# A change to a kernel

A Trainium2 kernel in raw Bass for eight cores. Each change is traced through the code before it is run; then its result is given, and at the end why.

## The inputs

From the reference program:

~~~python
kernel_name = 'mk_adj_preln_d4_adj_r2_ec4d1a'
~~~

The reference program's inputs, by name, type and shape, before any split over the cores:

~~~text
x: float32 [8, 1024, 128]
adj: int32 [8, 1024, 1024]
nodemask: float32 [8, 1024]
L0_gnn_weight: float32 [3, 128, 128]
L0_gnn_w_ih: float32 [384, 128]
L0_gnn_w_hh: float32 [384, 128]
L0_gnn_b_ih: float32 [384]
L0_gnn_b_hh: float32 [384]
L1_gnn_Wq: float32 [128, 128]
L1_gnn_Wk: float32 [128, 128]
L1_gnn_Wv: float32 [128, 128]
L1_gnn_Wo: float32 [128, 128]
L1_gnn_bo: float32 [128]
L2_gnn_W: float32 [128, 128]
L2_gnn_a: float32 [256, 1]
L3_gnn_W: float32 [128, 128]
L3_gnn_a: float32 [256, 1]
~~~

## The kernel

This version passes the check below. Parts that the changes do not touch are left out, as marked.

~~~python
from contextlib import ExitStack
from itertools import zip_longest
import concourse.bass as bass
from concourse import mybir
F32, BF16, F16, I32 = mybir.dt.float32, mybir.dt.bfloat16, mybir.dt.float16, mybir.dt.int32
ACT = mybir.ActivationFunctionType
ALU = mybir.AluOpType
P = 128
G, N, D = 8, 1024, 128
T = N // P
HALF = N // 2
TH = T // 2
LAYERS = 3
HEADS, HD = 8, 16
PAIRS = HEADS // 2
SLOT = 32
# ... lines 17 to 19 left out
ROWS = HD * len(Q_BLOCKS)
TOPS = 2
GROUP = P // 2
REST = HD * 2 * (PAIRS - 1)
TOP_UNIT = 64.0
LOW_TOP = -float(2 ** 21)
UNITS = 2 * PAIRS
ROW_BANKS, SCORE_BANKS = 3, 4
LAG = T // 2
UNIT_STEPS = T * PAIRS + LAG
AHEAD = 6
# ... lines 31 to 33 left out
LOWEST = -3.0e38
LOW_F2 = -float(2 ** 70)
YBUFS, GBUFS = 8, 4
STEPS = 2 * T
RELUS_AHEAD = 4
# ... lines 39 to 47 stand in the diff
STAGES = T
H_SCALE = float(2 ** 12)
PROBS = 16
OW = 132
GRU_COLS = {"ident": P, "wih_t": 3 * D, "w0_t": LAYERS * D, "whh_t": 3 * D, "bih": 3, "bhh": 3}
LATE_COLS = {"gat_wt": 2 * D, "gat_a": 4, "gat_arep": 4 * P, "wq": P + REST, "wk": P + REST, "wv": D, "wo": D,
# ... lines 54 to 59 left out
def build(nc, x, adj, adj_t, nodemask, gru_pack, late_pack, gat_w, out):
    with ExitStack() as ctx:
# ... lines 62 to 65 left out
        gru_s = sb("gru_s", [P, sum(GRU_COLS.values())])
        late_s = sb("late_s", [P, sum(LATE_COLS.values())])
        ident_s, wih_s, w0t_s, whh_s, bih_s, bhh_s = columns_of(gru_s, GRU_COLS)
        w0t_s = w0t_s.rearrange("p (l d) -> p l d", l=LAYERS)
        gwt_s, ga_s, garep_s, wq_s, wk_s, wv_s, wo_s, wo_last_s, bo_s, slotsum_s, rowparts_s = columns_of(late_s, LATE_COLS)
# ... lines 71 to 73 left out
        wo_last_s = wo_last_s.rearrange("p (b d) -> p b d", b=2)
# ... lines 75 to 79 left out
        identb_s = sb("identb_s", [P, P], BF16)
        minus_s = sb("minus_s", [PARTS, P], BF16)
        alone_col = sb("alone_col", [P, T], BF16)
# ... lines 83 to 109 left out
        xs = sb("xs", [P, T, D])
# ... lines 111 to 123 left out
        vp = sb("vp", [P, T, HEADS, SLOT])
        rowmax = sb("rowmax", [P, 2, PAIRS, 2 * T])
# ... lines 126 to 128 left out
        pvs = stage[:, 2:4, :].rearrange("p a (b n) -> p (a b) n", b=2).bitcast(F32)
        rl = stage[:, 4, 0:HALF].bitcast(F32)
        first_hi = stage[:, 5, :].bitcast(F16).rearrange("p (i n) -> p i n", i=4)
        rcp = sb("rcp", [P, 4 * TH])
        ctxn = stage[:, 0:2, :].rearrange("p a (b n) -> p (a b) n", b=2).bitcast(F32)
# ... lines 134 to 138 left out
        psum = ctx.enter_context(nc.psum_tensor("banks", [P, 8, HALF], F32))
        halves = (slice(0, HALF), slice(HALF, N))
        quarters = (slice(0, HALF // 2), slice(HALF // 2, HALF))
# ... lines 142 to 146 left out
        result = ctxn[:, 0:2, :].rearrange("p a n -> p (a n)")
        aggT, rT, zT, tT, nT, wT, zhT = (workn[:, k, :] for k in range(1, 8))
        hs = workn[:, 5, :]
        ctx_all = xn[:, :, :].rearrange("p t d -> p (t d)")
        squares = q_rows[:, PAIRS - 1, 0:4 * (P + REST)].bitcast(F32).rearrange("p (k c) -> p k c", k=2)
# ... lines 152 to 154 left out
        gy, gp = work[:, 0:YBUFS, :], work[:, YBUFS:YBUFS + GBUFS, :]
        gup, gexp = work[:, 12:14, :], work[:, 14:16, :]
        gw_sum = k_rows[:, 2:4, :].bitcast(F32)
        bank_a, bank_b = ((0, 1), (2, 3)), ((2, 3), (0, 1))
# ... lines 159 to 165 stand in the diff
        def last_in_bank(u):
            return max((m for m in BANK_STEPS if m < u and score_bank(m) == score_bank(u)), default=None)
        def less_top_bank(k, half):
            return (wh_banks[k][2], f2_bank[0])[half]
        def sums(k, half):
            b = (bank_b, bank_a)[half][k][0]
# ... lines 172 to 178 left out
        names = ("chain var_ready rstd_ready norm_ready turned hT_ready "
                 "hs_ready hnat_ready hi_ready lo_ready agg_ready aggT_ready hn_ready r_ready "
                 "n_ready z_ready rT_ready zT_ready wT_ready t_ready nT_ready h_ready back_ready "
                 "rowsq_ready sumsq_psum sumsq_saved bounded grow_ready product_ready shrink_ready weights_grown units_in "
                 "first_ready first_hi_ready rows0_ready proj_ready part1_ready rest_ready part2_ready rows_in maxpart_ready maxrow_ready rowmax_done "
                 "later_low later_rows hsum_ready crossed_in lone_psum lone_ready vsum_psum vsum_saved vsum_cut vsum_in "
# ... lines 185 to 191 stand in the diff
        max_in = [sem(f"max_in{u}") for u in range(UNITS)]
        def row_uses(unit):
            hp, half = divmod(unit, 2)
            return [("row", unit, hp, half * TH + i, a, h) for i in range(TH) for a in range(2) for h in range(2)]
        lead_uses = row_uses(0) + [("max", 0)] + row_uses(1)[:AHEAD]
        step_uses = row_uses(1)[AHEAD:]
        for unit in range(2, UNITS):
            rows = row_uses(unit)
# ... lines 200 to 206 stand in the diff
        def score_at(n):
            return ROW_BANKS + n % SCORE_BANKS
        def streams(step):
            at = [(half, *divmod(step - half * LAG, T)) for half in range(2)]
            return [(half, hp, kt) for half, hp, kt in at if step >= half * LAG and hp < PAIRS]
        jobs = [(step, half, hp, kt, a) for step in range(UNIT_STEPS) for a in (0, 1) for half, hp, kt in streams(step)]
        first_job = [sum(1 for j in jobs if j[0] < step) for step in range(UNIT_STEPS + 1)]
        def unit_ends(step):
            return [2 * hp + half for half, hp, kt in streams(step) if kt == T - 1]
# ... lines 216 to 222 left out
        def rows_of(eng, keys, part):
            blocks, src, dst = ((Q_BLOCKS, qp, q_rows), (K_BLOCKS, kp, k_rows))[keys]
            eng.wait_ge(S[("part1_ready", "part2_ready")[part]], 2 * (keys + 1))
            for n, p in enumerate(blocks):
                if p == part:
                    for a in range(2):
                        eng.dma_start(dst[a * GROUP + n * HD:a * GROUP + (n + 1) * HD, 1:PAIRS, :],
                                      src[a * REST // 2:(a + 1) * REST // 2, part, :]).then_inc(S["rows_in"], 16)
        @block.sync
        def _(sp):
            sp.dma_start(xs[:, :, :], x).then_inc(x_in, 16)
# ... lines 234 to 243 left out
            sp.dma_start(mask_s[:, :], nodemask).then_inc(S["mask_in"], 16)
# ... lines 245 to 249 left out
            for a in range(2):
                for hp in range(1, PAIRS):
                    sp.dma_start(k_rows[a * GROUP + ROWS:a * GROUP + ROWS + TOPS, hp, :], top_units[:, :]).then_inc(S["units_in"], 16)
            def contexts(hp):
                sp.wait_ge(S["divided"], hp + 1)
                for j in range(4):
                    row = (2 * hp + j % 2) * HD
                    sp.dma_start(ctx_all[row:row + HD, halves[j // 2]], ctxn[SLOT * j:SLOT * j + HD, hp, :]).then_inc(S["ctx_in"], 16)
# ... lines 258 to 274 left out
            for h in range(2):
                sp.wait_ge(S["result_ready"], h + 1)
# ... lines 277 to 280 left out
        def _(pool):
# ... lines 282 to 288 left out
            pool.memset(qp[:, 0, 0:HALF], 1.0).then_inc(filled_s, 1)
# ... lines 290 to 317 left out
            pool.tensor_scalar(product[:], grow[:, 0:1], grow[:, 1:2], HD ** 0.5, ALU.mult, ALU.mult).then_inc(S["product_ready"], 1)
# ... lines 319 to 345 left out
        def _(dve):
            v = nc.vector
            links = [0]
            def link(ins):
                links[0] += 1
                ins.then_inc(S["chain"], 1)
                dve.wait_ge(S["chain"], links[0])
# ... lines 353 to 362 left out
            def normalise_steps(h, summed=False):
                ts = range(h * TH, (h + 1) * TH)
                c = slice(h * TH, (h + 1) * TH)
                mark, before = chain()
                if not summed:
                    for t in ts:
                        last = v.bn_stats(stats[:, t, :], xs[:, t, :])
                    mark(last)
                    yield
                    before()
                for t in ts:
                    last = v.bn_aggr(mv[:, t, :], stats[:, t, :])
                mark(last)
                yield
                before()
                v.tensor_scalar(var[:, c], mv[:, c, 1], EPS, None, ALU.add).then_inc(S["var_ready"], 1)
                norms[0] += 1
                n = norms[0]
                yield
                dve.wait_ge(S["rstd_ready"], n)
                for t in ts:
                    v.tensor_scalar(xn[:, t, :], xs[:, t, :], mv[:, t, 0:1], rstd[:, t:t + 1],
                                    ALU.subtract, ALU.mult).then_inc(S["norm_ready"], 1)
            def normalise(*hs, summed=False):
                for _ in zip_longest(*(normalise_steps(h, summed) for h in hs)):
                    pass
            def flat(tiles, h):
                return tiles[:, h * TH:(h + 1) * TH, :].rearrange("p t d -> p (t d)")
            dve.wait_ge(x_in, 16)
            normalise(0, 1)
            for h in range(2):
                dve.wait_ge(S["norm_ready"], TH * (h + 1))
                v.tensor_scalar(hs[:, halves[h]], flat(xn, h), 0.0, H_SCALE, ALU.max, ALU.mult).then_inc(S["hs_ready"], 1)
            dve.wait_ge(gru_in, 16 * len(gru_loads))
            v.tensor_tensor(brz_s[:], bih_s[:], bhh_s[:], ALU.add).then_inc(consts_ready, 1)
            dve.wait_ge(consts_ready, 1)
            v.tensor_scalar(nbz_s[:], brz_s[:, 1:2], -1.0, None, ALU.mult).then_inc(consts_ready, 1)
# ... lines 400 to 412 left out
            v.tensor_copy(identb_s[:], ident_s[:]).then_inc(consts_ready, 1)
            v.tensor_copy(identh_s[:], ident_s[:]).then_inc(consts_ready, 1)
            v.tensor_scalar(minus_ident[:], ident_s[:], -1.0, None, ALU.mult).then_inc(consts_ready, 1)
            for l in range(LAYERS):
                for h in range(2):
                    c = halves[h]
                    if l:
                        dve.wait_ge(S["hi_ready"], 2 * l + h + 1)
                        v.scalar_tensor_tensor(out=h_lo[:, c], in0=psum[:, h, :], scalar=H_SCALE, in1=h_hi[:, c],
                                               op0=ALU.mult, op1=ALU.subtract).then_inc(S["lo_ready"], 1)
                if l == 1:
# ... lines 424 to 428 left out
                    v.tensor_scalar(minus_lows[:], ident_s[:], qmask_s, None, ALU.mult).then_inc(consts_ready, 1)
                for h in range(2):
# ... lines 431 to 436 left out
                    v.tensor_tensor(tT[:, c], psum[:, 2 + h, :], tT[:, c], ALU.add).then_inc(S["t_ready"], 1)
# ... lines 438 to 441 left out
                    link(v.tensor_tensor(tT[:, c], nT[:, c], wT[:, c], ALU.mult))
                    v.tensor_tensor(hT[:, c], tT[:, c], zhT[:, c], ALU.add).then_inc(S["h_ready"], 1)
            for h in range(2):
                dve.wait_ge(S["back_ready"], h + 1)
                link(v.tensor_tensor(flat(xs, h), psum[:, h, :], flat(xs, h), ALU.add))
            normalise(0, 1)
            for i, (keys, h, bank) in enumerate(FIRST_ROWS):
                dve.wait_ge(S["first_hi_ready"], i + 1)
                v.scalar_tensor_tensor(out=(q_rows, k_rows)[keys][:, 0, halves[h]], in0=first_hi[:, i, :], scalar=(qmask_s, kmask_s)[keys],
                                       in1=psum[:, bank, :], op0=ALU.mult, op1=ALU.add).then_inc(S["rows0_ready"], 1)
            for t in range(T):
                dve.wait_ge(stage_used[t], 1)
            def empty(use):
                n, kind = slot_at[use], use[0]
                bank = slot_bank(n)
                dve.wait_ge(S["slot_ready"], n + 1)
                if kind == "row":
                    _, unit, hp, t, a, h = use
                    if n >= 2:
                        dve.wait_ge(S["slot_free"], n - 1)
                    v.tensor_tensor_reduce(junk[:, n % 2, 0:HALF], psum[:, bank, :], noedge[:, t, halves[h]], 1.0, LOWEST,
                                           ALU.add, ALU.max, rowmax[:, h, hp, a * T + t:a * T + t + 1]
                                           ).then_inc(S["slot_free"], 1)
                elif kind == "max":
                    unit = use[1]
                    if unit >= 2:
                        dve.wait_ge(max_in[unit - 2], 16 * 2)
                    v.tensor_copy(maxrow[:, unit % 2, :], psum[0:2 * TOPS * TH, bank, :].bitcast(F16)[:, 0:P]
                                  ).then_inc(S["slot_free"], 1)
                    dve.wait_ge(S["slot_free"], n + 1)
                    dve.sem_inc(S["maxrow_ready"], 1)
                elif kind == "sum":
                    hp = use[1]
                    if hp:
                        dve.wait_ge(S["slot_free"], slot_at[("sum", hp - 1)] + 1)
                    link(v.reciprocal(rl[:], psum[:, bank, :]))
# ... lines 478 to 505 stand in the diff
                tops = [rowmax[:, h, hp, :].rearrange("p (a t) -> p a t", a=2)[:, :, half * TH:(half + 1) * TH] for h in range(2)]
                rest = maxrest[:, unit % 2, :].rearrange("p (a t) -> p a t", a=2)
                parts = maxpart[:, unit % 2, :].rearrange("p (a c t) -> p a c t", a=2, c=TOPS)
                dve.wait_ge(S["slot_free"], slot_at[("row", unit, hp, half * TH + TH - 1, 1, 1)] + 1)
                link(v.scalar_tensor_tensor(out=rest, in0=tops[0], scalar=LOW_TOP, in1=tops[1], op0=ALU.max, op1=ALU.max))
                link(v.tensor_scalar(parts[:, :, 0, :], rest, 1.0 / TOP_UNIT, None, ALU.mult))
# ... lines 512 to 518 stand in the diff
                    v.reciprocal(shrink[:], product[:]).then_inc(S["shrink_ready"], 1)
                empty(use)
                if use[0] == "row" and use[1] >= 1 and use[3:] == ((use[1] % 2) * TH + TH - 1, 1, 1):
                    cut_maxima(use[1])
            dve.wait_ge(S["slot_free"], slot_at[("row", 1, 0, T - 1, 1, 1)] + 1)
            link(v.tensor_tensor(gm[:], rowmax[:, 0, 0, 0:T], rowmax[:, 1, 0, 0:T], ALU.max))
# ... lines 525 to 532 stand in the diff
                half_maxima[0] += 1
                if n >= 2:
                    dve.wait_ge(S["rowmax_done"], n - 1)
                v.tensor_tensor_reduce(junk[:, n % 2, 0:HALF], psum[:, f2_bank[h], :], noedge[:, t, halves[h]], 1.0, LOW_F2,
                                       ALU.add, ALU.max, mf2h[:, h, t:t + 1]).then_inc(S["rowmax_done"], 1)
            for k in range(2):
                def row_maxima(t):
                    for h in range(2):
                        half_maximum(t, h)
                def maxima(half):
                    c = slice(half * TH, (half + 1) * TH)
                    part = [top_parts[:, c, p] for p in range(PARTS)]
                    dve.wait_ge(S["rowmax_done"], 2 * T * k + (FIRSTS[k] + TH, 2 * T)[half])
                    link(v.tensor_tensor(mf2[:, c], mf2h[:, 0, c], mf2h[:, 1, c], ALU.max))
                    dve.wait_ge(S["fcol_saved"], WH_BANKS * (k + 1))
                    v.tensor_scalar(gm[:, c], mf2[:, c], SLOPE, None, ALU.mult).then_inc(S["small"], 1)
                    link(v.scalar_tensor_tensor(out=gx[:, c], in0=mf2[:, c], scalar=1.0 - SLOPE, in1=fcol[:, c, 0],
                                                op0=ALU.mult, op1=ALU.add))
                    dve.wait_ge(S["small"], 2 * k + half + 1)
                    link(v.scalar_tensor_tensor(out=gx[:, c], in0=gx[:, c], scalar=0.0, in1=gm[:, c], op0=ALU.max, op1=ALU.add))
                    link(v.tensor_copy(part[0], gx[:, c]))
                    link(v.tensor_tensor(gx[:, c], gx[:, c], part[0], ALU.subtract))
                    link(v.tensor_copy(part[1], gx[:, c]))
                    v.tensor_tensor(part[2], gx[:, c], part[1], ALU.subtract).then_inc(S["top_ready"], 1)
                def exponent(u):
                    y = gy[:, u % YBUFS, :]
                    if u in ROW_STEPS:
                        dve.wait_ge(S["wsum_ready"], k * len(ROW_STEPS) + ROW_STEPS.index(u) + 1)
                        dve.wait_ge(S["rowrelu_ready"], k * len(ROW_STEPS) + ROW_STEPS.index(u) + 1)
                        v.tensor_tensor(y, gw_sum[:, ROW_STEPS.index(u) % 2, :], y, ALU.add).then_inc(S["arg_ready"], 1)
# ... lines 563 to 565 left out
                    v.scalar_tensor_tensor(out=y, in0=psum[:, score_bank(u), :], scalar=fcol[:, u % T, 2:3], in1=y,
                                           op0=ALU.add, op1=ALU.add).then_inc(S["arg_ready"], 1)
                def masked_row(u):
# ... lines 569 to 572 left out
                    v.scalar_tensor_tensor(out=gw_sum[:, ROW_STEPS.index(u) % 2, :], in0=noedge_t[:, t, halves[half]],
                                           scalar=fcol[:, t, 2:3], in1=psum[:, less_top_bank(k, half), :],
                                           op0=ALU.add, op1=ALU.add).then_inc(S["wsum_ready"], 1)
                def epilogue_steps(half):
                    c = slice(half * TH, (half + 1) * TH)
                    o = sums(k, half)
                    mark, before = chain()
                    dve.wait_ge(S["gpv_step"], k * STEPS + (half + 1) * T)
                    mark(v.reciprocal(rinv[:, c].rearrange("p (b t) -> p b t", b=2), o[:, :, :, D]))
                    yield
                    before()
                    if k == 0:
                        dve.wait_ge(S["mask_in"], 16)
                        mark(v.tensor_tensor(rinv[:, c], rinv[:, c], mask_s[:, c], ALU.mult))
                        yield
                        before()
                    for b in range(2):
                        last = v.tensor_tensor(gup[:, half, b * 2 * D:(b + 1) * 2 * D].rearrange("p (t d) -> p t d", t=2),
                                               o[:, b, :, 0:D], rinv[:, half * TH + 2 * b:half * TH + 2 * b + 2, None].to_broadcast([P, 2, D]),
                                               ALU.mult)
                    last.then_inc(S["gout_ready"], 1)
                    yield
                    dve.wait_ge(S["gout_ready"], 2 * k + half + 1)
                    x_h = flat(xs, half)
                    if k == 0:
                        dve.wait_ge(S["less_one"], half + 1)
                        mark(v.scalar_tensor_tensor(out=x_h, in0=gup[:, half, :], scalar=0.0, in1=x_h, op0=ALU.max, op1=ALU.add))
                        yield
                        before()
                        dve.wait_ge(S["elu_out"], half + 1)
                        mark(v.scalar_tensor_tensor(out=x_h, in0=gexp[:, half, :], scalar=1.0, in1=x_h, op0=ALU.min, op1=ALU.add))
                        yield
                        before()
# ... lines 606 to 615 stand in the diff
                maxima(0)
                for h in range(FIRSTS[k] - TH, 2):
                    half_maximum(TH, h)
                first_half = epilogue_steps(0)
                for u in range(STEPS):
# ... lines 621 to 625 left out
                    elif u == 4:
                        maxima(1)
                    elif u == T + 4:
                        for _ in range(3 if k == 0 else 2):
                            next(first_half, None)
                    elif u in (T + 5, T + 6):
                        next(first_half, None)
                for _ in first_half:
                    pass
                next_norm = normalise_steps(0) if k == 0 else iter(())
                for _ in range(NORM_FIRST):
                    next(next_norm, None)
# ... lines 638 to 653 stand in the diff
            def turn_in(k, banks=(0, 1), hs=(0, 1)):
                for h in hs:
                    act.wait_ge(S["turned"], 2 * k + h + 1)
                    a.activation(hT[:, h * HALF:(h + 1) * HALF], psum[:, banks[h], :], ACT.Relu).then_inc(S["hT_ready"], 1)
# ... lines 658 to 660 left out
            turn_in(0)
# ... lines 662 to 684 left out
            for k in range(2):
                a.activation(warep_s[:, k, 0, :], psum[:, 6 + k, 0:P], ACT.Copy, scale=1.0 - SLOPE).then_inc(S["gfold_ready"], 1)
                a.copy(warep_s[:, k, 1, :], psum[:, 6 + k, P:2 * P]).then_inc(S["gfold_ready"], 1)
                a.activation(gw_s[:, k, D:D + 2], psum[:, 6 + k, 2 * P:2 * P + 2], ACT.Copy, scale=1.0 - SLOPE
                             ).then_inc(S["gfold_ready"], 1)
                a.activation(gw_s[:, k, D + 2:D + 3], psum[:, 6 + k, 2 * P + 1:2 * P + 2], ACT.Copy, scale=SLOPE
                             ).then_inc(S["gfold_ready"], 1)
# ... lines 692 to 722 left out
            for h in range(2):
                a.activation(workn[:, h, 0:HALF], hT[:, halves[h]], ACT.Copy, accum_out=hsum[:, h:h + 1]).then_inc(S["hsum_ready"], 1)
# ... lines 725 to 729 left out
            def save(unit):
                hp, half = divmod(unit, 2)
                rows = slice(half * GROUP, (half + 1) * GROUP)
                act.wait_ge(S["pv_done"], hp * T + half * LAG + T)
                a.copy(pvs[rows, hp, :], psum[rows, 7, :]).then_inc(S["pair_saved"], 1)
            a.activation(exp_first[:], nbz_s[:], ACT.Exp)
            act.wait_ge(S["shrink_ready"], 1)
            for n, (step, half, hp, kt, _) in enumerate(jobs):
                if step >= 2 and n == first_job[step]:
                    for unit in unit_ends(step - 2):
                        save(unit)
                act.wait_ge(S["score_ready"], n + 1)
                if n >= PROBS:
# ... lines 743 to 748 stand in the diff
                def projected(b):
                    tiles = slice(b * PER_BANK, min((b + 1) * PER_BANK, T))
                    n = tiles.stop - tiles.start
                    return tiles, psum[:, wh_banks[k][b], 0:n * WEXT].rearrange("p (t c) -> p t c", c=WEXT)
# ... lines 753 to 765 left out
                    a.activation(gy[:, u % YBUFS, :], f1row[:, halves[u // T]], ACT.Relu, bias=fcol[:, u % T, 1:2]
                                 ).then_inc(S["relu_ready"], 1)
                def top_rows(half):
                    act.wait_ge(S["top_psum"], 2 * k + half + 1)
# ... lines 770 to 776 stand in the diff
                        f1_row(h)
                else:
                    f1_row(0)
                    columns(0)
                    states(0)
                    turn_in(3, bank_a[1], (1,))
# ... lines 783 to 796 left out
                for u in range(STEPS):
                    act.wait_ge(S["arg_ready"], k * STEPS + u + 1)
                    if u >= GBUFS:
                        act.wait_ge(S["gpv_step"], k * STEPS + u - GBUFS + 1)
# ... lines 801 to 805 left out
                    if k == 0 and u == T + 5:
                        act.wait_ge(S["gout_ready"], 1)
                        a.activation(gexp[:, 0, :], gup[:, 0, :], ACT.Exp).then_inc(S["elu_out"], 1)
                if k == 0:
                    turn_in(3, bank_a[1], (0,))
                    act.wait_ge(S["gout_ready"], 2)
                    a.activation(gexp[:, 1, :], gup[:, 1, :], ACT.Exp).then_inc(S["elu_out"], 1)
        @block.tensor
        def _(pe):
            mm = nc.tensor.matmul
            def keep_warm(n, bank, source=edge01[:, 0, :]):
                for _ in range(n):
                    mm(psum[:, bank, :], source[:, 0:P], source[:, 0:HALF], start=True, stop=True)
            def turn_out(k, banks=(0, 1), hs=(0, 1)):
                for h in hs:
                    for t in range(TH):
                        pe.wait_ge(S["norm_ready"], k * T + h * TH + t + 1)
                        last = nc.tensor.transpose(psum[:, banks[h], t * P:(t + 1) * P], xn[:, h * TH + t, :], ident_s[:])
                    last.then_inc(S["turned"], 1)
# ... lines 825 to 852 left out
            def input_gates(l, h):
                c = halves[h]
                pe.wait_ge(S["lo_ready"], 2 * l + h + 1)
                mm(psum[:, h, :], whh_s[:, 2 * D:3 * D], hT[:, c], start=True, stop=True).then_inc(S["hn_ready"], 1)
                pe.wait_ge(S["aggT_ready"], 2 * l + h + 1)
                mm(psum[:, 4 + h, :], wfold_s[:, l, 0:D], aggT[:, c], start=False, stop=True).then_inc(S["r_ready"], 1)
                mm(psum[:, 2 + h, :], wfold_s[:, l, 2 * D:3 * D], aggT[:, c], start=True, stop=True).then_inc(S["n_ready"], 1)
                mm(psum[:, 6 + h, :], wfold_s[:, l, D:2 * D], aggT[:, c], start=False, stop=True).then_inc(S["z_ready"], 1)
# ... lines 861 to 883 left out
            mm(psum[:, 4, 0:2], ones_s[:], rowsq[:], start=True, stop=True).then_inc(S["sumsq_psum"], 1)
            def lone_rows(h):
                for t in range(T):
                    pe.wait_ge(noedge_t_ready, t + 1)
                    last = mm(psum[0:PARTS, 5 - h, :], ones_b[:], noedge_t[:, t, halves[h]], start=(t == 0), stop=(t == T - 1))
# ... lines 889 to 894 left out
            for k in range(2):
                mm(psum[:, 6 + k, 0:2 * P], gwt_s[:, k, :], garep_s[:, k, :, :].rearrange("p c n -> p (c n)"), start=True, stop=True)
                last = mm(psum[:, 6 + k, 2 * P:2 * P + 2], gwt_s[:, k, :], ga_s[:, k, :], start=True, stop=True)
# ... lines 898 to 900 left out
            keep_warm(WARM_QKV, 2)
            turn_out(1)
            def slots_free(n):
                before = [m for m in range(n) if slot_bank(m) == slot_bank(n)]
                if before:
                    pe.wait_ge(S["slot_free"], before[-1] + 1)
            def row_product(use):
                _, unit, hp, t, a, h = use
                rows = slice(a * GROUP, a * GROUP + ROWS)
                return mm(psum[:, slot_bank(slot_at[use]), :], q_rows[rows, hp, t * P:(t + 1) * P],
                          k_rows[rows, hp, halves[h]], start=True, stop=True)
            def fill(use):
                n, kind = slot_at[use], use[0]
                bank = slot_bank(n)
                slots_free(n)
                if kind == "row":
                    last = row_product(use)
                elif kind == "max":
                    pe.wait_ge(S["maxpart_ready"], use[1] + 1)
                    last = nc.tensor.transpose(psum[0:2 * TOPS * TH, bank, :].bitcast(F16)[:, 0:P],
                                               maxpart[:, use[1] % 2, :], identh_s[:])
                elif kind == "sum":
# ... lines 923 to 957 stand in the diff
                              wv_s[:], start=True, stop=True)
                last.then_inc(S["v_psum"], 1)
            def mask(n):
                _, half, hp, kt, a = jobs[n]
                if n >= SCORE_BANKS:
                    pe.wait_ge(S["prob_ready"], n - SCORE_BANKS + 1)
                for r in range(2):
                    rows, cols = slice(r * GROUP, (r + 1) * GROUP), slice((r ^ half) * GROUP, ((r ^ half) + 1) * GROUP)
                    edges = (noedge_t[rows, kt, halves[0]], crossed[rows, kt, :])[half]
                    mm(psum[cols, score_at(n), :], identb_s[rows, rows], edges, start=True, stop=False, skip_group_check=True)
            def score(n):
                _, half, hp, kt, a = jobs[n]
                rows = slice(a * GROUP, a * GROUP + ROWS + TOPS)
                mm(psum[:, score_at(n), :], k_rows[rows, hp, kt * P:(kt + 1) * P], q_rows[rows, hp, halves[half]],
                   start=False, stop=True, skip_group_check=True).then_inc(S["score_ready"], 1)
            def context(step):
                pe.wait_ge(S["prob_ready"], first_job[step + 1])
                if step == 0:
                    pe.wait_ge(S["vsum_in"], 16)
                ns = range(first_job[step], first_job[step + 1])
                for n in ns:
                    _, half, hp, kt, a = jobs[n]
                    if kt == 0:
                        if hp:
                            pe.wait_ge(S["pair_saved"], 2 * hp + half - 1)
                        j = 2 * half + a
                        mm(psum[SLOT * j:SLOT * (j + 1), 7, :], vsum_rows[:, 2 * hp + a, :], lone[:, halves[half]],
                           start=True, stop=False, skip_group_check=True)
                for n in ns:
                    _, half, hp, kt, a = jobs[n]
                    j = 2 * half + a
                    last = mm(psum[SLOT * j:SLOT * (j + 1), 7, :], vp[:, kt, 2 * hp + a, :], work[:, n % PROBS, :],
                              start=False, stop=(kt == T - 1), skip_group_check=True)
                last.then_inc(S["pv_done"], 1)
            pe.wait_ge(S["weights_grown"], 2)
            for i, (keys, h, bank) in enumerate(FIRST_ROWS):
                pe.wait_ge(S["hT_ready"], 2 + h + 1)
                mm(psum[:, bank, :], w_rows[keys][:, 0:P], hT[:, halves[h]], start=True, stop=True).then_inc(S["first_ready"], 1)
            pe.wait_ge(S["lone_ready"], 2)
            pe.wait_ge(S["gfold_ready"], 2 * 4)
# ... lines 998 to 1008 left out
            def project_rest(keys, h):
                if keys:
                    pe.wait_ge(S["v_ready"], 1)
                mm(psum[0:REST, rest_bank[keys][h], :], w_rows[keys][:, P:P + REST], hT[:, halves[h]], start=True, stop=False,
                   skip_group_check=True).then_inc(S["proj_ready"], 1)
            def rest_low(keys):
                for h in range(2):
                    pe.wait_ge(S["part1_ready"], 2 * keys + h + 1)
                    mm(psum[0:REST, rest_bank[keys][h], :], minus_ident[0:REST, 0:REST], (qp, kp)[keys][0:REST, 0, halves[h]],
                       start=False, stop=True, skip_group_check=True).then_inc(S["rest_ready"], 1)
# ... lines 1019 to 1024 left out
            rows = iter(lead_uses)
# ... lines 1026 to 1051 left out
            for _ in range(AHEAD - ROW_BANKS):
                keep_warm(WARM_AHEAD, 7)
                next_rows(1)
            keep_warm(WARM_SCORES, 7)
            todo = step_uses[:last_max] + [("turn",)] + step_uses[last_max:]
            for step in range(UNIT_STEPS):
                for half, hp, kt in streams(step):
# ... lines 1059 to 1062 left out
                ns = list(range(first_job[step], first_job[step + 1]))
                for turn in range(2):
                    rows = []
                    while todo and len(rows) < 2:
                        if todo[0][0] == "sum" and step < T * todo[0][1] + LAG + T + 2:
                            break
                        use = todo.pop(0)
                        if use[0] == "turn":
                            break
                        if use[0] == "row":
                            rows.append(use)
                        else:
                            fill(use)
                            if use[0] == "sum":
                                break
                    a = 1 - rows[0][4] if rows else turn
                    now = [n for n in ns if jobs[n][4] == a]
                    if not todo and len(ns) == 2:
                        now = ns if turn == 0 else []
                    if rows and rows[0] == row_uses(2)[0]:
                        pe.wait_ge(S["rows_in"], 16 * ROW_LOADS)
                        pe.wait_ge(S["units_in"], 16 * 2 * (PAIRS - 1))
                    for n in now:
                        mask(n)
                    for i in range(2):
                        if i < len(rows):
                            slots_free(slot_at[rows[i]])
# ... lines 1090 to 1104 stand in the diff
                    return mm(psum[:, bank, :], minus_s[0:rows.shape[0], :], rows, start=False, stop=True, skip_group_check=True)
                def columns_of(f, bank, h):
                    return mm(psum[:, bank, :], warep_s[:, k, f, :], hT[:, halves[h]], start=True, stop=(f == 1), skip_group_check=True)
                def f2_of(h):
                    pe.wait_ge(S["hT_ready"], 2 * (2 + k) + h + 1)
                    columns_of(1, f2_bank[h], h).then_inc(S["f2_ready"], 1)
# ... lines 1111 to 1114 left out
                def states_of(ts):
                    for t in ts:
                        b = wh_banks[k][t // PER_BANK]
                        last = mm(psum[:, b, t % PER_BANK * WEXT:(t % PER_BANK + 1) * WEXT], hT[:, t * P:(t + 1) * P],
                                  gw_s[:, k, :], start=True, stop=True)
# ... lines 1120 to 1128 stand in the diff
                else:
                    pe.wait_ge(S["arg_ready"], k * STEPS)
                    turn_out(2 + k, a_banks, (0,))
                    f2_of(0)
                    f1_of(0)
                    pe.wait_ge(S["gout_ready"], 2 * k)
                    states_of(tiles_of(0))
                    keep_warm(WARM_HALF, f1_bank[1])
                    turn_out(2 + k, a_banks, (1,))
                    f2_of(1)
# ... lines 1139 to 1141 left out
                def gat_scores(u):
# ... lines 1143 to 1146 left out
                    elif b in f2_bank:
                        pe.wait_ge(S["rowmax_done"], 2 * (k + 1) * T)
                    mm(psum[:, b, :], identb_s[:], noedge_t[:, t, halves[half]], start=True, stop=False, skip_group_check=True)
# ... lines 1150 to 1154 left out
                    if u in (1, T):
                        if half:
                            pe.wait_ge(S["rowmax_done"], 2 * (k + 1) * T)
                        mm(psum[:, less_top_bank(k, half), :], minus_s[:], top_row[:, halves[half]], start=True, stop=True
                           ).then_inc(S["lesstop_psum"], 1)
                def continue_rows():
                    pe.wait_ge(S["wh_ready"], WH_BANKS * (k + 1))
                    keep_warm(WARM_ROWS, wh_banks[k][2])
# ... lines 1163 to 1169 left out
                pe.wait_ge(S["rowmax_done"], 2 * k * T + FIRSTS[k] + TH)
# ... lines 1171 to 1175 left out
                for u in range(STEPS):
# ... lines 1177 to 1184 left out
                    if u == T:
                        pe.wait_ge(S["wsum_ready"], k * len(ROW_STEPS) + sum(m < T for m in ROW_STEPS))
# ... lines 1187 to 1190 left out
                    last.then_inc(S["gpv_step"], 1)
# ... lines 1192 to 1241 left out
        for core in range(G):
# ... lines 1243 to 1249 left out
~~~

## The check

Each version is built for the chip and then run in the instruction-level simulator with its race detector on. The run must end, and the outputs must be finite and agree with the reference within bounds. A version can fail by a data race, a semaphore race, a deadlock, NaN or inf, wrong values, a read of memory that it has not written, or a refusal by the build. The simulator fills memory that was never written with NaN and refuses most reads of bytes that still belong to an earlier tile.

## Change 1, to the kernel above

~~~diff
--- before.py
+++ after.py
@@ -39,9 +39,9 @@
 TOP_AT = 5
 ROW_STEPS = (9, 11, 13, 15)
 BANK_STEPS = tuple(u for u in range(STEPS) if u not in ROW_STEPS)
-FIRSTS = (TH, TH + 1)
+FIRSTS = (TH + 1, TH + 1)
 NORM_FIRST = 3
-WARM_START, WARM_FOLD, WARM_QKV, WARM_TOPS, WARM_AHEAD, WARM_SCORES, WARM_NORM, WARM_HALF = 21, 13, 7, 8, 2, 3, 20, 5
+WARM_START, WARM_FOLD, WARM_QKV, WARM_TOPS, WARM_AHEAD, WARM_SCORES, WARM_NORM, WARM_HALF = 21, 13, 7, 8, 2, 3, 6, 5
 WARM_MAXIMA, WARM_ROWS = ((2, 2), (4, 4)), 4
 WEXT = D + 3
 PER_BANK = 3
@@ -159,7 +159,7 @@
         wh_banks = tuple((b[0], b[1], a[0]) for a, b in zip(bank_a, bank_b))
         WH_BANKS = len(wh_banks[0])
         f1_bank, f2_bank = (4, 7), (5, 6)
-        last_sums, spread = 7, (4, 5, 6, 7)
+        wo_bank, sums_bank, spread = (0, 3), 2, ((1, 1), (4, 7))
         def score_bank(u):
             n = BANK_STEPS.index(u)
             return (4, 7)[n % 2] if u < T else (4, 7, 6)[n % 3]
@@ -185,7 +185,7 @@
                  "slot_ready slot_free v_psum v_ready score_ready prob_ready pv_done pair_saved "
                  "wh_psum wh_ready f2_ready f1_psum f1_ready fcol_saved alone_ready alone_psum alone_saved "
                  "small less_one top_ready top_psum toprow_ready lesstop_psum wsum_ready rowrelu_ready gscore_ready relu_ready arg_ready gprob_ready "
-                 "gpv_step gout_ready elu_out result_ready mask_in divided ctx_in rcp_ready spread_ready last_divided wo_ready gfold_ready").split()
+                 "gpv_step gout_ready elu_out result_ready mask_in divided ctx_in last_summed rcp_ready spread_ready last_divided wo_ready gfold_ready").split()
         S = {n: sem(n) for n in names}
         stage_in = [sem(f"stage_in{k}") for k in range(STAGES)]
         stage_used = [sem(f"stage_used{k}") for k in range(STAGES)]
@@ -200,7 +200,7 @@
             step_uses += rows[:2] + [("max", unit - 1)] + rows[2:]
         last_max = len(step_uses)
         step_uses += [("max", UNITS - 1)] + [("sum", hp) for hp in range(PAIRS - 1)]
-        slot_order = lead_uses + step_uses + [("sum", PAIRS - 1), ("wo",)]
+        slot_order = lead_uses + step_uses
         slot_at = {u: n for n, u in enumerate(slot_order)}
         def slot_bank(n):
             return n % ROW_BANKS
@@ -478,28 +478,26 @@
                     v.tensor_tensor(ctxn[:, hp, :], pvs[:, hp, :], rl[:], ALU.mult).then_inc(S["slot_free"], 1)
                     dve.wait_ge(S["slot_free"], n + 1)
                     dve.sem_inc(S["divided"], 1)
-            def last_contexts():
-                n = slot_at[("sum", PAIRS - 1)]
-                hp = PAIRS - 1
-                dve.wait_ge(S["slot_ready"], n + 1)
-                link(v.reciprocal(rcp[:], psum[:, last_sums, 0:4 * TH]))
-                v.tensor_copy(rl[:].rearrange("p (c r) -> p c r", r=SLOT), rcp[:, :, None].to_broadcast([P, 4 * TH, SLOT])
+            def last_sums(h):
+                c, r = slice(2 * TH * h, 2 * TH * (h + 1)), slice(HALF // 2 * h, HALF // 2 * (h + 1))
+                dve.wait_ge(S["last_summed"], h + 1)
+                link(v.reciprocal(rcp[:, c], psum[:, sums_bank, c]))
+                v.tensor_copy(rl[:, r].rearrange("p (c r) -> p c r", r=SLOT), rcp[:, c, None].to_broadcast([P, 2 * TH, SLOT])
                               ).then_inc(S["rcp_ready"], 1)
-                def divide(i):
-                    c = slice(i * P, (i + 1) * P)
-                    dve.wait_ge(S["spread_ready"], i + 1)
-                    v.tensor_tensor(ctxn[:, hp, c], pvs[:, hp, c], psum[:, spread[i], 0:P], ALU.mult).then_inc(S["last_divided"], 1)
-                def add(i):
-                    dve.wait_ge(S["wo_ready"], i + 1)
-                    x_i = xs[:, i:T:TH, :]
-                    link(v.tensor_tensor(x_i, psum[:, i, 0:2 * P].rearrange("p (h d) -> p h d", h=2), x_i, ALU.add))
-                    for t in (i, i + TH):
+            def last_divide(h):
+                rows = slice(h * GROUP, (h + 1) * GROUP)
+                for b in range(2):
+                    dve.wait_ge(S["spread_ready"], 2 * h + b + 1)
+                    v.tensor_tensor(ctxn[rows, PAIRS - 1, quarters[b]], pvs[rows, PAIRS - 1, quarters[b]],
+                                    psum[rows, spread[h][b], quarters[b]], ALU.mult).then_inc(S["last_divided"], 1)
+            def last_add(h):
+                for b in range(2):
+                    ts = range(h * TH + 2 * b, h * TH + 2 * b + 2)
+                    x_b = flat(xs, h)[:, quarters[b]]
+                    dve.wait_ge(S["wo_ready"], 2 * h + b + 1)
+                    link(v.tensor_tensor(x_b, psum[:, wo_bank[h], quarters[b]], x_b, ALU.add))
+                    for t in ts:
                         last = v.bn_stats(stats[:, t, :], xs[:, t, :])
-                    return last
-                for i in range(TH):
-                    divide(i)
-                for i in range(TH):
-                    last = add(i)
                 link(last)
             def cut_maxima(unit):
                 hp, half = divmod(unit, 2)
@@ -512,7 +510,7 @@
                 v.scalar_tensor_tensor(out=parts[:, :, 1, :], in0=parts[:, :, 0, :], scalar=-TOP_UNIT, in1=rest,
                                        op0=ALU.mult, op1=ALU.add).then_inc(S["maxpart_ready"], 1)
             dve.wait_ge(noedge_t_ready, T)
-            for use in slot_order[:-2]:
+            for use in slot_order:
                 if use == ("max", 0):
                     cut_maxima(0)
                     dve.wait_ge(S["product_ready"], 1)
@@ -525,8 +523,13 @@
             v.tensor_scalar(alone_col[:], gm[:], NO_EDGE / 2, NO_EDGE, ALU.is_lt, ALU.mult).then_inc(S["alone_ready"], 1)
             dve.wait_ge(late_in, 16 * len(late_loads))
             link(v.tensor_tensor(xs[:, :, :], xs[:, :, :], bo_s[:, None, :].to_broadcast([P, T, D]), ALU.add))
-            last_contexts()
-            normalise(0, 1, summed=True)
+            last_sums(0)
+            last_divide(0)
+            last_add(0)
+            normalise(0, summed=True)
+            last_sums(1)
+            last_divide(1)
+            last_add(1)
             half_maxima = [0]
             def half_maximum(t, h):
                 n = half_maxima[0]
@@ -606,10 +609,19 @@
                     else:
                         v.scalar_tensor_tensor(out=result[:, halves[half]], in0=gup[:, half, :], scalar=0.0, in1=x_h,
                                                op0=ALU.max, op1=ALU.add).then_inc(S["result_ready"], 1)
+                def last_norm(summed):
+                    steps = normalise_steps(1, summed)
+                    for _ in range(NORM_FIRST - summed):
+                        next(steps)
+                    dve.wait_ge(S["f2_ready"], 1 if summed else 3)
+                    for t in range(2):
+                        half_maximum(t, 0)
+                    for _ in steps:
+                        pass
+                    for t in range(2, FIRSTS[k]):
+                        half_maximum(t, 0)
                 if k == 0:
-                    dve.wait_ge(S["f2_ready"], 1)
-                    for t in range(FIRSTS[0]):
-                        half_maximum(t, 0)
+                    last_norm(summed=True)
                 dve.wait_ge(S["f2_ready"], 2 * (k + 1))
                 for t in range(TH):
                     half_maximum(t, 1)
@@ -638,16 +650,7 @@
                 for _ in zip_longest(next_norm, epilogue_steps(1)):
                     pass
                 if k == 0:
-                    last_norm = normalise_steps(1)
-                    for _ in range(NORM_FIRST):
-                        next(last_norm)
-                    dve.wait_ge(S["f2_ready"], 3)
-                    for t in range(2):
-                        half_maximum(t, 0)
-                    for _ in last_norm:
-                        pass
-                    for t in range(2, FIRSTS[1]):
-                        half_maximum(t, 0)
+                    last_norm(summed=False)
         @block.scalar
         def _(act):
             a = nc.scalar
@@ -743,6 +746,7 @@
                     act.wait_ge(S["pv_done"], jobs[n - PROBS][0] + 1)
                 a.activation(work[:, n % PROBS, :], psum[:, score_at(n), :], ACT.Exp, scale=shrink[:]).then_inc(S["prob_ready"], 1)
             save(UNITS - 1)
+            turn_in(2, bank_a[0], (0,))
             act.wait_ge(S["alone_psum"], 1)
             a.copy(alone_row[:], psum[0:1, 7, :].bitcast(BF16)).then_inc(S["alone_saved"], 1)
             for k in range(2):
@@ -770,7 +774,7 @@
                     a.copy(top_row[:, halves[half]], psum[0:PARTS, bank_a[k][1], :].bitcast(BF16)[:, 0:HALF]
                            ).then_inc(S["toprow_ready"], 1)
                 if k == 0:
-                    turn_in(2, bank_a[0])
+                    turn_in(2, bank_a[0], (1,))
                     for b in range(WH_BANKS):
                         columns(b)
                     for h in range(2):
@@ -923,35 +927,42 @@
                     pe.wait_ge(S["pair_saved"], 2 * use[1] + 2)
                     last = mm(psum[:, bank, :], slotsum_s[:], pvs[:, use[1], :], start=True, stop=True)
                 last.then_inc(S["slot_ready"], 1)
-            def project(*ts):
+            def project(h):
                 rows = (PAIRS - 1) * 2 * HD
-                if ts[0] == 0:
-                    pe.wait_ge(S["slot_free"], slot_at[("sum", PAIRS - 2)] + 1)
+                if h:
+                    pe.wait_ge(S["prob_ready"], len(jobs))
+                else:
                     pe.wait_ge(S["ctx_in"], 16 * 4 * (PAIRS - 1))
-                    pe.wait_ge(S["prob_ready"], len(jobs))
-                for t in ts:
-                    mm(psum[:, t % TH, t // TH * P:(t // TH + 1) * P], ctx_all[0:rows, t * P:(t + 1) * P], wo_s[0:rows, :],
-                       start=(t < TH), stop=False, skip_group_check=True)
-            def project_last():
-                hp = PAIRS - 1
-                project(0, 1, 2)
-                pe.wait_ge(S["pair_saved"], UNITS)
                 for i in range(TH):
-                    last = mm(psum[:, last_sums, 4 * i:4 * (i + 1)], pvs[:, hp, i * P:(i + 1) * P], slotsum_s[:, 0:P:SLOT],
-                              start=True, stop=True)
-                last.then_inc(S["slot_ready"], 1)
-                project(3, 4, 5)
-                pe.wait_ge(S["rcp_ready"], 1)
+                    t = h * TH + i
+                    mm(psum[:, wo_bank[h], i * P:(i + 1) * P], ctx_all[0:rows, t * P:(t + 1) * P], wo_s[0:rows, :],
+                       start=(i == 0), stop=False, skip_group_check=True)
+            def sum_last(h):
+                rows = slice(h * GROUP, (h + 1) * GROUP)
+                pe.wait_ge(S["slot_free"], slot_at[("sum", PAIRS - 2)] + 1)
+                pe.wait_ge(S["pair_saved"], UNITS - 1 + h)
                 for i in range(TH):
-                    mm(psum[:, spread[i], 0:P], rl[:, i * P:(i + 1) * P], ident_s[:],
-                       start=True, stop=True).then_inc(S["spread_ready"], 1)
-                project(6, 7)
+                    n = 2 * (TH * h + i)
+                    last = mm(psum[:, sums_bank, n:n + 2], pvs[rows, PAIRS - 1, i * P:(i + 1) * P],
+                              slotsum_s[rows, h * GROUP:(h + 1) * GROUP:SLOT], start=True, stop=True)
+                last.then_inc(S["last_summed"], 1)
+            def spread_last(h):
+                rows = slice(h * GROUP, (h + 1) * GROUP)
+                pe.wait_ge(S["rcp_ready"], h + 1)
                 for i in range(TH):
-                    pe.wait_ge(S["last_divided"], i + 1)
-                    for h in range(2):
-                        last = mm(psum[:, i, h * P:(h + 1) * P], ctxn[:, hp, i * P:(i + 1) * P], wo_last_s[:, h, :],
-                                  start=False, stop=True, skip_group_check=True)
-                    last.then_inc(S["wo_ready"], 1)
+                    n = (TH * h + i) * GROUP
+                    last = mm(psum[rows, spread[h][i // 2], i * P:(i + 1) * P], rl[:, n:n + GROUP], ident_s[:], start=True, stop=True)
+                    if i % 2:
+                        last.then_inc(S["spread_ready"], 1)
+            def project_last(h):
+                rows = slice(h * GROUP, (h + 1) * GROUP)
+                for i in range(TH):
+                    if i % 2 == 0:
+                        pe.wait_ge(S["last_divided"], 2 * h + i // 2 + 1)
+                    last = mm(psum[:, wo_bank[h], i * P:(i + 1) * P], ctxn[rows, PAIRS - 1, i * P:(i + 1) * P], wo_last_s[rows, h, :],
+                              start=False, stop=(i == TH - 1), skip_group_check=True)
+                    if i % 2:
+                        last.then_inc(S["wo_ready"], 1)
             def values(h):
                 for t in range(TH):
                     last = mm(psum[:, 5 + h, t * P:(t + 1) * P], hT[:, (h * TH + t) * P:(h * TH + t + 1) * P],
@@ -1090,15 +1101,26 @@
                             row_product(rows[i]).then_inc(S["slot_ready"], 1)
                         if i < len(now):
                             score(now[i])
+                    if turn and step == UNIT_STEPS - 3:
+                        sum_last(0)
+                    elif turn and step == UNIT_STEPS - 2:
+                        spread_last(0)
+                        project(0)
+                    elif turn and step == UNIT_STEPS - 1:
+                        project_last(0)
                     if step and turn:
                         context(step - 1)
             context(UNIT_STEPS - 1)
-            project_last()
-            pe.wait_ge(S["alone_ready"], 1)
-            for t in range(T):
-                last = nc.tensor.transpose(psum[0:1, 7, :].bitcast(BF16)[:, t * P:(t + 1) * P], alone_col[:, t:t + 1], identb_s[:])
-            last.then_inc(S["alone_psum"], 1)
-            keep_warm(WARM_NORM, 4)
+            project(1)
+            sum_last(1)
+            turn_out(2, bank_a[0], (0,))
+            spread_last(1)
+            project_last(1)
+            def turn_alone():
+                pe.wait_ge(S["alone_ready"], 1)
+                for t in range(T):
+                    last = nc.tensor.transpose(psum[0:1, 7, :].bitcast(BF16)[:, t * P:(t + 1) * P], alone_col[:, t:t + 1], identb_s[:])
+                last.then_inc(S["alone_psum"], 1)
             for k in range(2):
                 a_banks = bank_a[k]
                 def less_rows(bank, rows):
@@ -1120,9 +1142,11 @@
                         if t % PER_BANK == PER_BANK - 1 or t == T - 1:
                             last.then_inc(S["wh_psum"], 1)
                 if k == 0:
-                    turn_out(2 + k, a_banks)
-                    for h in range(2):
-                        f2_of(h)
+                    f2_of(0)
+                    turn_alone()
+                    keep_warm(WARM_NORM, 4)
+                    turn_out(2 + k, a_banks, (1,))
+                    f2_of(1)
                     states_of(range(T))
                     for h in range(2):
                         f1_of(h)
~~~

### Trace

1. The hunks in order.
   - Constants: `FIRSTS` (4,5) becomes (5,5); `WARM_NORM` 20 becomes 6.
   - Banks: `wo_bank=(0,3)`, `sums_bank=2`, `spread=((1,1),(4,7))`.
   - Names: `last_summed` is added.
   - `slot_order` loses ("sum",3) and ("wo",).
   - DVE: `last_sums/last_divide/last_add(h)` replace `last_contexts`, touching rcp, rl, ctxn, xs, stats and banks 2, 1, 4, 7, 0, 3.
   - DVE: the loop runs over the whole `slot_order`; half 0 is normalised before `last_sums(1)`.
   - DVE: `last_norm(summed)` serves both uses.
   - ACT: `turn_in(2,...)` is split by half.
   - PE: `project`, `sum_last`, `spread_last`, `project_last` per half, called at steps 33 to 35 and after the loop.
   - PE: `turn_alone` moves behind `f2_of(0)`, and `turn_out(2)` is split.

2. Can PE block at step 33? UNIT_STEPS = 8*4+4 = 36. `sum_last(0)` waits for `slot_free` of ("sum",2) and `pair_saved` 7. The sum entry may be popped from step 8*2+4+8+2 = 30. About 106 rows at four a step are gone near step 27, so it is filled before 33. Unit 6 ends at step 31; ACT saves it before the first job of step 33, after `pv_done` 32, which `context(31)` gave in step 32. ACT needs nothing later from PE. No cycle.

3. Steps 34 and 35. `spread_last(0)` waits `rcp_ready` 1, given by `last_sums(0)` after `last_summed` 1. `project(0)` waits ctx_in 192, from three `divided` increments. `project_last(0)` waits `last_divided` 1 and 2. DVE reaches these after alone_col and the `bo_s` addition, neither of which needs a later PE instruction in the printed lines. The middle of SP's queue is left out; the printed `contexts` needs only `divided`.

4. Are banks 0, 1 and 2 free then? They are the slot banks. ("sum",2) is now the last slot, and its `slot_free` increment is on DVE behind all earlier ones, so `slot_free` at its count covers every slot. Banks 3 to 6 are score banks: `project(1)` into bank 3 first waits `prob_ready` of all jobs. Bank 7 is read by `save(7)`, and `sum_last(1)` waits `pair_saved` 8 before `spread_last(1)` writes it. These handovers hold.

5. Shapes. `sum_last(0)`, i=0: lhsT `pvs[0:64,3,0:128]`, rhs two slotsum columns, output [128,2] at columns 0:2; for h=1, i=3, columns 14:16. rcp has 16 columns. `rl[:, r]` holds 8x32 values per half; `spread_last` takes columns n = 64*(4h+i), which are 32 times two slots. With ident the output is [64,128] at partitions 64h. That matches pvs rows. `wo_last_s[rows,h,:]` keeps the rows where half h's slots stand. Values line up.

6. ctx_all is a view of xn. Does `normalise(0)` overwrite what `project(1)` reads? It writes tiles 0 to 3, columns 0:512; `project(1)` reads tiles 4 to 7. Half 1 of xn is written only after `last_add(1)`, hence after `wo_ready` 4. Disjoint or ordered.

7. Order after the loop. PE: project(1), sum_last(1), turn_out half 0, spread_last(1), project_last(1), f2_of(0). DVE: normalise(0), last_sums(1), divide, add, then last_norm waiting `f2_ready` 1. `turn_out` needs norm_ready 17 to 20, from `normalise(0)`; `f2_of(0)` needs hT_ready 5, from ACT's half-0 `turn_in`, which follows save(7). ACT's `alone_psum` wait is met by `turn_alone` after that. No cycle.

8. Counts. Normalisations still run half 0, half 1, in the same number, so the rstd order stands; its producer is left out. With `FIRSTS[0]`=5, 5+4 = 9 row maxima precede `maxima(0)`, whose wait is 5+4 = 9; then only h=1 of t=4 follows. Two summed `next` calls stop after var, as three unsummed did. Consistent.

9. Now access inside one bank. In `spread_last(0)`, `spread[0]` is (1,1): i=0,1 write bank 1, partitions 0:64, columns 0:256, then `spread_ready` becomes 1; i=2,3 follow at once with no wait, into bank 1, the same partitions, columns 256:512. DVE's `last_divide(0)`, b=0, waits `spread_ready >= 2*h + b + 1` = 1 and reads `psum[0:64, 1, 0:256]`. Is there anything between that read and the writes of i=2,3? PE's next wait is in `project(0)`, after them. So the two are unordered on bank 1, quadrants 0 and 1. The columns are disjoint, so no byte is shared, yet the Trainium skill's PSUM page says any two engines on one bank and quadrant at once collide, disjoint columns included, and that the hardware does not arbitrate.

10. The same question for `project_last(0)`. After i=1, `wo_ready` is 1. PE's wait for i=2 is `last_divided` 2, which DVE gives before it enters `last_add(0)`. DVE then reads `psum[:, 0, 0:256]` on `wo_ready` 1 while i=2,3 write bank 0, columns 256:512, all quadrants. Nothing orders them. It recurs for h=1 in bank 3. For h=1 the spread uses banks 4 and 7, so that pair is clean.

11. Did the removed code have this shape? There each spread tile had its own bank of `(4, 5, 6, 7)`, and `wo_ready` i came after both matmuls of bank i, so reads fell on finished banks. The `save` of unit rows in bank 7 beside PE writes touches different 64-partition halves, thus different quadrants. The protection was removed here.

12. Other operands: partition starts 0 and 64 are alike for pvs, PSUM and ctxn; the divide has one PSUM input. `sum_last(1)` into bank 2 follows DVE's read of columns 0:8, through `last_divided` 2. `turn_alone` and `keep_warm` in banks 7 and 4 follow `last_divided` 4. All ordered.

13. Forecast: no deadlock or wrong index is found. The first fault met is the read of bank 1 in `last_divide(0)` beside the matmuls i=2,3 of `spread_last(0)`, followed by bank 0 in `last_add(0)`. Both are expected to be reported as PSUM bank conflicts. The remaining doubt is whether the detector counts disjoint columns of a bank; if it goes by bytes alone the version should pass.

Verdict before the run: it fails with a data race (chance of passing: 42 in 100).

### Result

The version failed with a data race.

~~~text
PsumBankConflict: PSUM bank conflict (core 0): DVE READ(banks) and the earlier PE WRITE(banks) both use PSUM bank 1, partitions 0-31, and nothing orders them: the earlier instruction is PE instruction #940 and engine DVE is only synchronized with PE instructions through #938.
Prior Instruction I-3476 :  PE Matmult out=[dt.float32@banks_set+896:[[4096, 64], [1, 128]]] in=[dt.float32@gru_s_set:[[1286, 128], [1, 128]], dt.float32@stage_set+4288:[[8192, 128], [1, 64]]] start_tensor_calc=True stop_tensor_calc=True tile_size=(128, 64) tile_position=(0, 0)  update:S[spread_ready]++1
Current Instruction I-968 : DVE TensorTensor wait:S[spread_ready]>=1 out=[dt.float32@stage_set+1536:[[8192, 64], [1, 256]]] in=[dt.float32@stage_set+3584:[[8192, 64], [1, 256]], dt.float32@banks_set+512:[[4096, 64], [1, 256]]] op=AluOpType.mult  update:S[last_divided]++1
~~~

## Trying a fix

Step 9 found it. The DVE TensorTensor reading `banks` at 512 is `last_divide(0)`, `b = 0`; the PE Matmult at 896 (#940) is `i = 3` of `spread_last(0)`, still in bank 1, while `spread_ready` 1 covers only through #938. Each wait must cover the whole bank; step 10's `wo_ready` reads need this too.

~~~diff
--- before.py
+++ after.py
@@ -488,5 +488,5 @@
                 rows = slice(h * GROUP, (h + 1) * GROUP)
                 for b in range(2):
-                    dve.wait_ge(S["spread_ready"], 2 * h + b + 1)
+                    dve.wait_ge(S["spread_ready"], max(2, 2 * h + b + 1))
                     v.tensor_tensor(ctxn[rows, PAIRS - 1, quarters[b]], pvs[rows, PAIRS - 1, quarters[b]],
                                     psum[rows, spread[h][b], quarters[b]], ALU.mult).then_inc(S["last_divided"], 1)
@@ -495,5 +495,5 @@
                     ts = range(h * TH + 2 * b, h * TH + 2 * b + 2)
                     x_b = flat(xs, h)[:, quarters[b]]
-                    dve.wait_ge(S["wo_ready"], 2 * h + b + 1)
+                    dve.wait_ge(S["wo_ready"], 2 * h + 2)
                     link(v.tensor_tensor(x_b, psum[:, wo_bank[h], quarters[b]], x_b, ALU.add))
                     for t in ts:
~~~

The half 0 divides now wait for all four spread matmuls in bank 1, and both adds wait for all four projections in bank 0 or 3. Half 1 keeps its split waits on banks 4 and 7. No cycle arises: PE needs no divide between spread matmuls, and `last_divided` 2 or 4 is given before `last_add`. The remaining risk is a later fault that the first conflict hid, perhaps in a left-out line. Chance of passing: 80 in 100.

The patched version passed the check.

The run confirms that the patched waits leave no conflict the check reports; the patched version was not run on a chip. The patch cures the fault. It gives up the overlap of half 0's first divide, and of each half's first add, with the later matmuls into the same bank. The increments in `spread_last` and `project_last` were another place to mend. The two hunks were tested only together, so the `wo_ready` one is not proven alone.

## Why change 1 failed

The rule that two engines must not meet in one bank and 32-partition quadrant, disjoint columns included, stands on the Trainium skill's PSUM page. That page reports an error status and wrong data where such accesses overlap, so a run on a chip can end with that status and wrong results (not run). In the first passing kernel each spread product had its own bank of `(4, 5, 6, 7)`, and `wo_ready` rose only after the last matmul into its bank.

The trace in hindsight. The forecast was right. Step 9 decided it and holds: it names the bank, the `spread_ready` value and the unordered i=2,3 writes. Step 10's second fault, in `last_add`, is sound on the printed lines; no message shows it, as the run stopped first, and the patched version does not have it. The result settles step 13's doubt: disjoint columns of one bank are reported. Step 3 noted that the middle of SP's queue is left out, and step 8 that the rstd producer is; neither bears on this fault.

To carry over. When several matmuls are packed into one PSUM bank and a semaphore is raised part-way, check that no later matmul into that bank and quadrant can run beside the other engine's read or write that the early increment releases, even at other columns.
